# A change to a kernel

A Trainium2 kernel in Tile for eight cores. Each change is traced through the code before it is run; then its result is given, and at the end why.

## The inputs

From the reference program:

~~~python
kernel_name = 'mk_seq_preln_d1_jaxref_r4_d73c2d'
_drawn_inputs = setup_float32
def setup_float32(seed: int=0):
    np.random.seed(seed)
    _w = jnp.asarray
    def _L0_attn_setup():
        import jax, jax.numpy as jnp
        import numpy as np
        D_MODEL = 256
        NUM_HEADS = 16
        B, S = (1, 1024)
        key = jax.random.key(0)
        kx, kq, kk, kv, ko = jax.random.split(key, 5)
        std = (1.0 / D_MODEL) ** 0.5
        def trunc(k):
            return std * jax.random.truncated_normal(k, -3.0, 3.0, (D_MODEL, D_MODEL), dtype=jnp.float32)
        return {'x': jax.random.normal(kx, (B, S, D_MODEL), dtype=jnp.float32), 'W_Q': trunc(kq), 'W_K': trunc(kk), 'W_V': trunc(kv), 'W_O': trunc(ko)}
    _L0_attn_in = _L0_attn_setup()
    def _L0_ffn_setup():
        import jax, jax.numpy as jnp
        import numpy as np
        HIDDEN = 256
        MOE_FF = 128
        SHARED_FF = 704
        NUM_EXPERTS = 16
        TOP_K = 2
        NORM_TOPK = True
        key = jax.random.key(0)
        ks = jax.random.split(key, 8)
        s = 0.02
        return {'layer_input': jax.random.normal(ks[0], (1, 512, HIDDEN), dtype=jnp.float32), 'gate_w': jax.random.normal(ks[1], (NUM_EXPERTS, HIDDEN), dtype=jnp.float32) * s, 'w_gate_up': jax.random.normal(ks[2], (NUM_EXPERTS, HIDDEN, 2 * MOE_FF), dtype=jnp.float32) * s, 'w_down': jax.random.normal(ks[3], (NUM_EXPERTS, MOE_FF, HIDDEN), dtype=jnp.float32) * s, 'shared_w_gate': jax.random.normal(ks[4], (SHARED_FF, HIDDEN), dtype=jnp.float32) * s, 'shared_w_up': jax.random.normal(ks[5], (SHARED_FF, HIDDEN), dtype=jnp.float32) * s, 'shared_w_down': jax.random.normal(ks[6], (HIDDEN, SHARED_FF), dtype=jnp.float32) * s, 'shared_gate_w': jax.random.normal(ks[7], (1, HIDDEN), dtype=jnp.float32) * s}
    _L0_ffn_in = _L0_ffn_setup()
    _d = {'L0_attn_x': _L0_attn_in['x'], 'L0_attn_W_Q': _L0_attn_in['W_Q'], 'L0_attn_W_K': _L0_attn_in['W_K'], 'L0_attn_W_V': _L0_attn_in['W_V'], 'L0_attn_W_O': _L0_attn_in['W_O'], 'L0_ffn_gate_w': _L0_ffn_in['gate_w'], 'L0_ffn_w_gate_up': _L0_ffn_in['w_gate_up'], 'L0_ffn_w_down': _L0_ffn_in['w_down'], 'L0_ffn_shared_w_gate': _L0_ffn_in['shared_w_gate'], 'L0_ffn_shared_w_up': _L0_ffn_in['shared_w_up'], 'L0_ffn_shared_w_down': _L0_ffn_in['shared_w_down'], 'L0_ffn_shared_gate_w': _L0_ffn_in['shared_gate_w']}
    _x0 = _d['L0_attn_x']
    _d['L0_attn_x'] = jax.random.normal(jax.random.fold_in(jax.random.key(0), 1), (8, 512, 256), dtype=_x0.dtype)
    del _x0
    return _d
def setup_float32(seed=0):
    import zlib
    import numpy as np
    out = dict(_drawn_inputs(seed))
    spreads = {}
    factors = {'L0_ffn_gate_w': 7.261,
     'L0_ffn_w_gate_up': 6.734,
     'L0_ffn_w_down': 6.73,
     'L0_ffn_shared_w_gate': 4.117,
     'L0_ffn_shared_w_up': 4.06,
     'L0_ffn_shared_w_down': 4.078,
     'L0_ffn_shared_gate_w': 8.0}
    for name, (base, spread) in spreads.items():
        noise = np.random.default_rng([zlib.crc32(name.encode()), seed]).standard_normal(out[name].shape)
        drawn = base * np.exp(spread * noise) if base else spread * noise
        out[name] = jnp.asarray(drawn.astype(out[name].dtype))
    for name, factor in factors.items():
        out[name] = (out[name] * factor).astype(out[name].dtype)
    return out
def setup_inputs():
    return {k: jnp.asarray(v).astype(jnp.bfloat16) for k, v in setup_float32(0).items()}
~~~

## The kernel

This version passes the check below.

~~~python
from contextlib import ExitStack
import concourse.bass as bass
import concourse.tile as tile
from concourse import mybir
from concourse.masks import make_identity
BF = mybir.dt.bfloat16
HF = mybir.dt.float16
F32 = mybir.dt.float32
ALU = mybir.AluOpType
ACT = mybir.ActivationFunctionType
P = 128
S = 512
D = 256
NT = 4
H = 16
E = 16
FF = 704
FB = 6
EPS = 1e-5
DEN_MIN = 1e-20
DEN_MAX = 1e30
BIG = 3.0e38
SILU_FROM = 2
GUARD = 128
FLAG = (0, 16, 0, 0)
def input_shard_spec():
    return {"L0_attn_x": (("core_a", "core_b", "hbm"), None, None)}
class Kernel:
    def __init__(self, tc, ins, outs, ctx):
        self.tc, self.nc, self.ins, self.out = tc, tc.nc, ins, outs[0]
        self.kept = {}
        self.late = []
        self.redo = False
        self.pool = ctx.enter_context(tc.tile_pool(name="main", bufs=1))
        self.wk = ctx.enter_context(tc.tile_pool(name="work", bufs=2))
        self.dram = ctx.enter_context(tc.tile_pool(name="dram", bufs=1, space=bass.MemoryType.DRAM))
        self.ps = ctx.enter_context(tc.tile_pool(name="ps", bufs=1, space=bass.MemoryType.PSUM))
    def sb(self, shape, dt, name):
        if name not in self.kept:
            self.kept[name] = self.pool.tile(shape, dt, name=name)
        return self.kept[name]
    def gu(self, shape, dt):
        return self.ps.tile(shape, dt, name="gu", bufs=2)
    def one(self, shape, dt):
        return self.ps.tile(shape, dt, name="acc", bufs=1)
    def sc(self, shape, dt):
        return self.ps.tile(shape, dt, name="sc", bufs=4)
    def load(self):
        nc, ins, sb = self.nc, self.ins, self.sb
        self.x = sb([P, NT, D], BF, "x")
        nc.sync.dma_start(out=self.x[:], in_=ins["L0_attn_x"][0].rearrange("(i p) d -> p i d", p=P))
        self.wraw = {}
        for k, eng in (("K", nc.scalar), ("Q", nc.scalar), ("V", nc.sync), ("O", nc.sync)):
            t = sb([P, 2, D], BF, "w" + k)
            eng.dma_start(out=t[:], in_=ins["L0_attn_W_" + k].rearrange("(t p) d -> p t d", p=P))
            self.wraw[k] = t
        self.gw = sb([32, D], BF, "gw")
        nc.vector.memset(self.gw[:], 0.0)
        nc.sync.dma_start(out=self.gw[0:E, :], in_=ins["L0_ffn_gate_w"][:, :])
        nc.sync.dma_start(out=self.gw[E : E + 1, :], in_=ins["L0_ffn_shared_gate_w"][:, :])
        self.sgr = sb([P, FB, D], BF, "sgr")
        self.sur = sb([P, FB, D], BF, "sur")
        for t, k in ((self.sgr, "L0_ffn_shared_w_gate"), (self.sur, "L0_ffn_shared_w_up")):
            nc.sync.dma_start(out=t[:, 0:5, :], in_=ins[k][0:640, :].rearrange("(t p) d -> p t d", p=P))
            nc.sync.dma_start(out=t[0:64, 5, :], in_=ins[k][640:FF, :])
        self.sdr = sb([P, 2, FF], BF, "sdr")
        nc.sync.dma_start(out=self.sdr[:], in_=ins["L0_ffn_shared_w_down"].rearrange("(t p) f -> p t f", p=P))
        self.wgu = sb([P, E, 2, 256], BF, "wgu")
        self.wdn = sb([P, E, D], BF, "wdn")
        for q in range(4):
            for e in range(4 * q, 4 * q + 4, 2):
                nc.sync.dma_start(
                    out=self.wgu[:, e : e + 2],
                    in_=ins["L0_ffn_w_gate_up"][e : e + 2].rearrange("e (k p) f -> p e k f", p=P),
                )
            nc.sync.dma_start(
                out=self.wdn[:, 4 * q : 4 * q + 4],
                in_=ins["L0_ffn_w_down"][4 * q : 4 * q + 4].rearrange("e f d -> f e d"),
            )
    def warm(self, n):
        nc = self.nc
        if not hasattr(self, "z"):
            self.z = self.sb([P, 256], BF, "warm")
            nc.vector.memset(self.z[:], 0.0)
        pm = self.ps.tile([P, D], F32, name="acc", bufs=1)
        for _ in range(n):
            nc.tensor.matmul(pm[:], lhsT=self.z[:, 0:P], rhs=self.z[:], start=True, stop=True)
    def constants(self):
        nc, sb = self.nc, self.sb
        self.ident = sb([P, P], BF, "ident")
        make_identity(nc, self.ident[:])
        self.idh = sb([P, P], HF, "idh")
        nc.vector.tensor_copy(self.idh[:], self.ident[:])
        nc.vector.memset(sb([P, 1], BF, "one")[:], 1.0)
        self.mhalf = sb([P, NT], F32, "mhalf")
        nc.vector.memset(self.mhalf[:], -0.5)
        self.eps = sb([P, NT], F32, "eps")
        nc.vector.memset(self.eps[:], EPS)
        self.wqT = sb([P, 2, H, 32], BF, "wqT")
        self.wkT = sb([P, 2, H, 32], BF, "wkT")
        nc.vector.memset(self.wqT[:], 0.0)
        nc.vector.memset(self.wkT[:], 0.0)
        self.vaug = sb([P, NT, H, 17], HF, "vaug")
        nc.vector.memset(self.vaug[:, :, :, 16:17], 1.0)
        self.causal = sb([P, P], BF, "causal")
        nc.gpsimd.memset(self.causal[:], 1.0)
        nc.gpsimd.affine_select(
            out=self.causal[:], in_=self.causal[:], pattern=[[1, P]],
            compare_op=ALU.is_ge, fill=0.0, base=0, channel_multiplier=-1,
        )
        self.sgT = sb([P, 2, FB * P], BF, "sgT")
        self.suT = sb([P, 2, FB * P], BF, "suT")
        self.sdT = sb([P, FB, D], BF, "sdT")
        for t in (self.sgT, self.suT):
            nc.gpsimd.memset(t[:, :, FF:], 0.0)
        nc.gpsimd.memset(self.sdT[64:P, FB - 1, :], 0.0)
        self.rep = [sb([P, 8], F32, f"rep{p}") for p in range(NT)]
        for p in range(NT):
            nc.gpsimd.memset(self.rep[p][:], BIG)
    def stats(self, x, n, tag, between=None):
        nc = self.nc
        st = self.wk.tile([P, n, 6], F32, name=tag + "st")
        mv = self.wk.tile([P, n, 2], F32, name=tag + "mv")
        rs = self.wk.tile([P, n], F32, name=tag + "rs")
        for i in range(n):
            nc.vector.bn_stats(out=st[:, i, :], in_=x[:, i, :])
            if between and i == 1:
                between()
        for i in range(n):
            nc.vector.bn_aggr(out=mv[:, i, :], in_=st[:, i, :])
        nc.gpsimd.tensor_tensor(out=rs[:], in0=mv[:, :, 1], in1=self.eps[:, 0:n], op=ALU.add)
        nc.gpsimd.tensor_tensor(out=rs[:], in0=rs[:], in1=self.mhalf[:, 0:n], op=ALU.pow)
        return mv, rs
    def transposes(self, pt, pieces, ident=None):
        ident = ident or self.ident
        for i, src in pieces:
            r, c = src.shape
            self.nc.tensor.transpose(pt[0:c, i, 0:r], src, ident[0:r, 0:r])
    def ln1(self):
        sb, nc = self.sb, self.nc
        self.stat = [None] * NT
        self.xn = sb([P, NT, D], HF, "xn")
        for lo, hi in ((0, 1), (1, NT)):
            mv, rs = self.stats(self.x[:, lo:hi], hi - lo, f"ln1{lo}", (lambda: self.norm1(0)) if lo else None)
            for i in range(lo, hi):
                self.stat[i] = (mv[:, i - lo, 0:1], rs[:, i - lo : i - lo + 1])
        self.wvT = sb([P, 2, D], BF, "wvT")
        self.woT = sb([P, 2, D], BF, "woT")
        self.qT = [sb([P, 4, P], HF, f"qT{t}") for t in range(NT)]
        self.kT = [sb([P, 4, P], HF, f"kT{t}") for t in range(NT)]
    def norm1(self, t):
        self.nc.vector.tensor_scalar(
            out=self.xn[:, t, :], in0=self.x[:, t, :], scalar1=self.stat[t][0], scalar2=self.stat[t][1],
            op0=ALU.subtract, op1=ALU.mult,
        )
    def qkv_weights(self, k, alloc):
        nc, w = self.nc, self.wraw[k]
        pt = alloc([P, 8, P], BF)
        self.transposes(pt, [(2 * dk + o, w[:, o, dk * P : (dk + 1) * P]) for dk in range(2) for o in range(2)])
        yield
        if k in "QK":
            dst = self.wqT if k == "Q" else self.wkT
            for dk in range(2):
                nc.scalar.copy(
                    dst[:, dk, :, 0:16], pt[:, 2 * dk : 2 * dk + 2, :].rearrange("p t (h e) -> p (t h) e", e=16)
                )
        else:
            dst = self.wvT if k == "V" else self.woT
            nc.scalar.copy(dst[:].rearrange("p a b -> p (a b)"), pt[:, 0:4, :].rearrange("p a b -> p (a b)"))
        yield
    def qkv(self, t):
        nc, xn = self.nc, self.xn
        pt = self.sc([P, 8, P], HF)
        self.transposes(pt, [(dk, xn[:, t, dk * P : (dk + 1) * P]) for dk in range(2)], self.idh)
        yield
        xnT = self.wk.tile([P, 2, P], HF, name="xnT", bufs=4)
        (nc.scalar.copy if t >= 2 else nc.vector.tensor_copy)(xnT[:], pt[:, 0:2, :])
        yield
        for wT, dst in ((self.wkT, self.kT), (self.wqT, self.qT)):
            pm = self.sc([P, 4, P], F32)
            for g in range(4):
                for dk in range(2):
                    nc.tensor.matmul(
                        pm[:, g, :], lhsT=wT[:, dk, 4 * g : 4 * g + 4, :].rearrange("p h e -> p (h e)"),
                        rhs=xnT[:, dk, :], start=dk == 0, stop=dk == 1,
                    )
            if dst is self.qT or t == 1:
                nc.scalar.copy(dst[t][:], pm[:])
            else:
                nc.vector.tensor_copy(dst[t][:], pm[:])
        pm = self.sc([P, S], F32)
        for dk in range(2):
            nc.tensor.matmul(
                pm[:, 0:D], lhsT=xnT[:, dk, :], rhs=self.wvT[:, dk, :], start=dk == 0, stop=dk == 1,
            )
        nc.scalar.copy(self.vaug[:, t, :, 0:16], pm[:, 0:D].rearrange("p (h e) -> p h e", e=16))
        yield
    def gate_weights(self):
        nc = self.nc
        self.gwT = self.sb([P, 2, 32], BF, "gwT")
        pt = self.gu([P, 8, P], BF)
        self.transposes(pt, [(dk, self.gw[:, dk * P : (dk + 1) * P]) for dk in range(2)])
        yield
        nc.vector.tensor_copy(self.gwT[:], pt[:, 0:2, 0:32])
        yield
    def up_weights(self, src, dst, dk):
        pt = self.gu([P, 8, P], BF)
        self.transposes(pt, [(f, src[0 : P if f < 5 else 64, f, dk * P : (dk + 1) * P]) for f in range(FB)])
        yield
        self.nc.vector.tensor_copy(dst[:, dk, 0:FF], pt[:].rearrange("p a b -> p (a b)")[:, 0:FF])
        yield
    def down_weights(self, f0):
        nc = self.nc
        pt = self.gu([P, 8, P], BF)
        self.transposes(
            pt,
            [
                ((f - f0) * 2 + t, self.sdr[:, t, f * P : f * P + (P if f < 5 else 64)])
                for f in range(f0, f0 + 3) for t in range(2)
            ],
        )
        yield
        n = 3 if f0 == 0 else 2
        nc.vector.tensor_copy(
            self.sdT[:, f0 : f0 + n, :].rearrange("p f d -> p (f d)"),
            pt[:, 0 : 2 * n, :].rearrange("p a b -> p (a b)"),
        )
        if f0:
            nc.vector.tensor_copy(self.sdT[0:64, 5, :], pt[0:64, 4:6, :].rearrange("p a b -> p (a b)"))
        yield
    GS = (4, 2, 1, 1)
    def scores(self, p, m):
        nc = self.nc
        nb, gs = p + 1, self.GS[p]
        scs = [self.sc([P, gs, nb, P], F32) for _ in range(4)]
        for gi in range(gs):
            for kt in range(nb):
                for j in range(4):
                    r = slice(32 * j, 32 * j + 32)
                    nc.tensor.matmul(
                        scs[j][:, gi, kt, :], lhsT=self.kT[kt][r, m * gs + gi, :], rhs=self.qT[p][r, m * gs + gi, :],
                        start=True, stop=True,
                    )
        self.pr[p, m] = self.wk.tile([P, 4, gs, nb, P], BF, name="pr", bufs=3)
        self.scs = scs
    def exps(self, p, m, js):
        nc, pr, gs = self.nc, self.pr[p, m], self.GS[p]
        for j in js:
            nc.scalar.activation(out=pr[:, j], in_=self.scs[j][:], func=ACT.Exp, scale=0.25)
            if p == 0:
                nc.vector.tensor_tensor(
                    out=pr[:, j, :, p, :], in0=pr[:, j, :, p, :],
                    in1=self.causal[:].unsqueeze(1).to_broadcast([P, gs, P]), op=ALU.mult,
                )
    def mask(self, p, m, j):
        pr = self.pr[p, m]
        self.nc.gpsimd.affine_select(
            out=pr[:, j : j + 2, :, p, :], in_=pr[:, j : j + 2, :, p, :], pattern=[[0, 2], [0, self.GS[p]], [1, P]],
            compare_op=ALU.is_ge, fill=0.0, base=0, channel_multiplier=-1,
        )
    def values(self, p, m):
        nc = self.nc
        nb, gs = p + 1, self.GS[p]
        if m == 0:
            self.py[p] = self.ps.tile([P, H, 17], F32, name="py", bufs=1)
        py = self.py[p]
        pr = self.pr[p, m]
        for j in range(4):
            for gi in range(gs):
                h = 4 * (m * gs + gi) + j
                for kt in range(nb):
                    nc.tensor.matmul(
                        py[:, h, :], lhsT=pr[:, j, gi, kt, :], rhs=self.vaug[:, kt, h, :],
                        start=m == 0 and j == 0 and gi == 0 and kt == 0, stop=kt == nb - 1, skip_group_check=True,
                    )
    def safe(self, p, py):
        nc = self.nc
        ok = self.wk.tile([P, H], F32, name="ok")
        nc.vector.tensor_scalar(out=ok[:], in0=py[:, :, 16], scalar1=DEN_MAX, scalar2=None, op0=ALU.is_le)
        nc.vector.scalar_tensor_tensor(
            out=self.sb([P, NT, H], BF, "flags")[:, p, :], in0=py[:, :, 16], scalar=DEN_MIN, in1=ok[:],
            op0=ALU.is_ge, op1=ALU.mult,
        )
    def count_safe(self, every):
        nc = self.nc
        pf = self.sc([1, 8], F32)
        nc.tensor.matmul(pf[:], lhsT=self.sb([P, 1], BF, "one")[:], rhs=every[:, :, D], start=True, stop=True)
        yield
        self.count = self.sb([1, 1], mybir.dt.int32, "count")
        nc.vector.tensor_reduce(out=self.count[:], in_=pf[:], axis=mybir.AxisListType.X, op=ALU.min)
        yield
    def subtract_max(self):
        nc, wk = self.nc, self.wk
        kb = self.sb([P, 4], F32, "kb")
        kc = self.sb([P, 1], F32, "kc")
        nc.gpsimd.memset(kb[:], 0.0)
        nc.gpsimd.affine_select(
            out=kb[:], in_=kb[:], pattern=[[-32, 4]], compare_op=ALU.not_equal, fill=64.0, base=-16,
            channel_multiplier=1,
        )
        nc.vector.tensor_reduce(out=kc[:], in_=kb[:], axis=mybir.AxisListType.X, op=ALU.add)
        fut = self.sb([P, P], F32, "future")
        nc.gpsimd.memset(fut[:], 0.0)
        nc.gpsimd.affine_select(
            out=fut[:], in_=fut[:], pattern=[[-1, P]], compare_op=ALU.is_ge, fill=-BIG, base=0, channel_multiplier=1,
        )
        for p in range(NT):
            nb = p + 1
            mm = wk.tile([P, 4, 4, 32], HF, name="mm")
            nc.vector.memset(mm[:], 0.0)
            for g in range(4):
                for j in range(4):
                    r = slice(32 * j, 32 * j + 32)
                    sc = self.sc([P, nb, P], F32)
                    for kt in range(nb):
                        nc.tensor.matmul(
                            sc[:, kt, :], lhsT=self.qT[p][r, g, :], rhs=self.kT[kt][r, g, :], start=True, stop=True
                        )
                    dg = wk.tile([P, P], F32, name="dg")
                    mx = wk.tile([P, 2], F32, name="mx")
                    nc.vector.tensor_tensor(out=dg[:], in0=sc[:, p, :], in1=fut[:], op=ALU.add)
                    nc.vector.tensor_reduce(out=mx[:, 0:1], in_=dg[:], axis=mybir.AxisListType.X, op=ALU.max)
                    if p:
                        nc.vector.tensor_reduce(
                            out=mx[:, 1:2], in_=sc[:, 0:p, :], axis=mybir.AxisListType.XY, op=ALU.max
                        )
                        nc.vector.tensor_tensor(out=mx[:, 0:1], in0=mx[:, 0:1], in1=mx[:, 1:2], op=ALU.max)
                    nc.vector.tensor_scalar(
                        out=mm[:, g, j, 16:17], in0=mx[:, 0:1], scalar1=-1.0 / 64, scalar2=None, op0=ALU.mult
                    )
            pt = self.sc([P, 4, P], HF)
            self.transposes(
                pt, [(g, mm[:, g].rearrange("p a b -> p (a b)")) for g in range(4)], self.idh
            )
            nc.vector.tensor_tensor(out=self.qT[p][:], in0=self.qT[p][:], in1=pt[:], op=ALU.add)
        for t in range(NT):
            nc.vector.tensor_scalar(
                out=self.kT[t][:], in0=self.kT[t][:], scalar1=kc[:], scalar2=None, op0=ALU.add
            )
    def once_more(self, send, store):
        self.redo = True
        self.subtract_max()
        for p in range(NT):
            for m in range(4 // self.GS[p]):
                self.scores(p, m)
                self.exps(p, m, range(4))
                if p:
                    self.mask(p, m, 0)
                    self.mask(p, m, 2)
                self.values(p, m)
            for _ in self.chain(p):
                pass
            for u in range(len(self.UNITS)):
                self.gate(p, u)
                self.up(p, u)
                self.flush()
                self.down(p, u, 0)
                self.down(p, u, 1)
            send(p)
        for p in range(NT):
            store(p)
        self.redo = False
    def chain(self, p):
        nc, wk = self.nc, self.wk
        py = self.py[p]
        alloc = self.one if p == 0 else self.sc
        if not self.redo and p < NT - 1:
            self.safe(p, py)
        rd = wk.tile([P, H], F32, name="rd")
        nc.vector.reciprocal(out=rd[:], in_=py[:, :, 16])
        yn = wk.tile([P, H, 16], HF, name="yn")
        nc.vector.tensor_tensor(
            out=yn[:], in0=py[:, :, 0:16], in1=rd[:].unsqueeze(2).to_broadcast([P, H, 16]), op=ALU.mult
        )
        yield
        yf = yn[:].rearrange("p h e -> p (h e)")
        pt = alloc([P, 4, P], HF)
        self.transposes(pt, [(dk, yf[:, dk * P : (dk + 1) * P]) for dk in range(2)], self.idh)
        yield
        yT = wk.tile([P, 2, P], HF, name="yT")
        nc.vector.tensor_copy(yT[:], pt[:, 0:2, :])
        yield
        po = alloc([P, D], F32)
        for g in range(2):
            nc.tensor.matmul(po[:], lhsT=yT[:, g, :], rhs=self.woT[:, g, :], start=g == 0, stop=g == 1)
        yield
        x1 = self.sb([P, 1, D], F32, f"x1_{p}")
        nc.vector.tensor_tensor(out=x1[:, 0, :], in0=po[:], in1=self.x[:, p, :], op=ALU.add)
        mv, rs = self.stats(x1, 1, "ln2")
        yield
        xh = wk.tile([P, D], HF, name="xh")
        nc.vector.tensor_scalar(
            out=xh[:], in0=x1[:, 0, :], scalar1=mv[:, 0, 0:1], scalar2=rs[:, 0:1], op0=ALU.subtract, op1=ALU.mult
        )
        yield
        pt = alloc([P, 4, P], HF)
        self.transposes(pt, [(dk, xh[:, dk * P : (dk + 1) * P]) for dk in range(2)], self.idh)
        yield
        xT = self.sb([P, 2, P], HF, f"xT_{p}")
        nc.vector.tensor_copy(xT[:], pt[:, 0:2, :])
        w2 = self.sb([P, 2], F32, f"w2_{p}")
        cB = self.sb([P, E, P], BF, f"cB_{p}")
        self.st[p] = (x1, xT, w2, cB)
        yield
        pl = alloc([P, 32], F32)
        for i in range(2):
            nc.tensor.matmul(pl[:], lhsT=xT[:, i, :], rhs=self.gwT[:, i, :], start=i == 0, stop=i == 1)
        yield
        lg = wk.tile([P, 32], F32, name="lg")
        top = wk.tile([P, 8], F32, name="top")
        mr = wk.tile([P, E], F32, name="mr")
        th = wk.tile([P, 2], F32, name="th")
        tn = wk.tile([P, 1], F32, name="tn")
        m1 = wk.tile([P, E], F32, name="m1")
        cb = wk.tile([P, E], BF, name="cb")
        f = 0.5 if p < SILU_FROM else 1.0
        nc.vector.tensor_copy(lg[:], pl[:])
        nc.vector.max(out=top[:], in_=lg[:, 0:E])
        nc.vector.tensor_tensor(out=lg[:, E + 1 : E + 2], in0=top[:, 1:2], in1=top[:, 0:1], op=ALU.subtract)
        nc.scalar.activation(out=th[:], in_=lg[:, E : E + 2], func=ACT.Tanh, scale=0.5)
        nc.vector.tensor_copy(self.rep[p][:, 0:2], top[:, 0:2])
        nc.vector.match_replace(out=mr[:], in_to_replace=self.rep[p][:], in_values=lg[:, 0:E], imm_value=-BIG)
        yield
        nc.vector.tensor_scalar(
            out=w2[:], in0=th[:], scalar1=0.5 * f, scalar2=0.5 * f, op0=ALU.mult, op1=ALU.add
        )
        nc.vector.tensor_scalar(out=tn[:], in0=th[:, 1:2], scalar1=-f, scalar2=None, op0=ALU.mult)
        nc.vector.tensor_scalar(
            out=mr[:], in0=mr[:], scalar1=-BIG, scalar2=w2[:, 1:2], op0=ALU.is_equal, op1=ALU.mult
        )
        nc.vector.tensor_scalar(
            out=m1[:], in0=lg[:, 0:E], scalar1=top[:, 0:1], scalar2=tn[:, 0:1], op0=ALU.is_equal, op1=ALU.mult
        )
        nc.vector.tensor_tensor(out=cb[:], in0=mr[:], in1=m1[:], op=ALU.add)
        yield
        if p == 0:
            pb = self.sc([P, 4, P], F32)
            for e in range(4):
                nc.tensor.matmul(
                    pb[:, e, :], lhsT=cb[:, e : e + 1].to_broadcast([P, P]), rhs=self.ident[:], start=True, stop=True
                )
            nc.scalar.copy(cB[:, 0:4, :], pb[:])
        e0 = 0 if p else 4
        pc = alloc([P, 4, P], BF)
        self.transposes(pc, [(0, cb[:])])
        yield
        cT = wk.tile([E, P], BF, name="cT")
        nc.vector.tensor_copy(cT[:], pc[0:E, 0, :])
        if f"cd_{p}" not in self.kept:
            self.kept[f"cd_{p}"] = self.dram.tile([E, P], BF, name=f"cd_{p}")
        cd = self.kept[f"cd_{p}"]
        nc.sync.dma_start(out=cd[:], in_=cT[:])
        nc.sync.dma_start(out=cB[:, e0:], in_=cd[e0:].partition_broadcast(P))
        yield
    UNITS = [("s", 0, 3), ("s", 3, 3)] + [("e", e, 4) for e in range(0, E, 4)]
    def up_mm(self, p, u, gi, part=None):
        kind, b, n = self.UNITS[u]
        xT = self.st[p][1]
        ps = (self.sc if p >= SILU_FROM and u % 2 else self.gu)([P, 4, P], F32)
        for i in part or range(n):
            for dk in range(2):
                if kind == "s":
                    w = (self.sgT, self.suT)[gi][:, dk, (b + i) * P : (b + i + 1) * P]
                else:
                    w = self.wgu[:, b + i, dk, gi * P : (gi + 1) * P]
                self.nc.tensor.matmul(ps[:, i, :], lhsT=w, rhs=xT[:, dk, :], start=dk == 0, stop=dk == 1)
        return ps
    def gate(self, p, u):
        kind, b, n = self.UNITS[u]
        g = self.up_mm(p, u, 0)
        t = self.wk.tile([P, 4, P], BF, name="t", bufs=4)
        if p < SILU_FROM:
            tg = self.wk.tile([P, 4, P], HF, name="tg", bufs=2)
            self.nc.scalar.activation(out=tg[:, 0:n], in_=g[:, 0:n], func=ACT.Tanh, scale=0.5)
            self.nc.vector.scalar_tensor_tensor(
                out=t[:, 0:n], in0=tg[:, 0:n], scalar=1.0, in1=g[:, 0:n], op0=ALU.add, op1=ALU.mult
            )
        else:
            self.nc.scalar.activation(out=t[:, 0:n], in_=g[:, 0:n], func=ACT.Silu)
        if kind == "e" and p == NT - 1:
            tc = self.wk.tile([P, 4, P], BF, name="tc", bufs=3)
            self.nc.vector.tensor_tensor(out=tc[:], in0=t[:], in1=self.st[p][3][:, b : b + 4, :], op=ALU.mult)
            t = tc
        self.t[p, u] = t
    def up(self, p, u):
        nc = self.nc
        kind, b, n = self.UNITS[u]
        t = self.t[p, u]
        if p == NT - 1 and u == len(self.UNITS) - 1:
            self.h[p, u] = h = [self.wk.tile([P, 2, P], BF, name=f"h{i}", bufs=1) for i in range(2)]
            for i in range(2):
                ups = self.up_mm(p, u, 1, range(2 * i, 2 * i + 2))
                nc.vector.tensor_tensor(
                    out=h[i][:], in0=ups[:, 2 * i : 2 * i + 2], in1=t[:, 2 * i : 2 * i + 2], op=ALU.mult
                )
            return
        ups = self.up_mm(p, u, 1)
        h = self.wk.tile([P, 4, P], BF, name="h", bufs=4)
        self.h[p, u] = h
        if kind == "s" or p == NT - 1:
            nc.vector.tensor_tensor(out=h[:, 0:n], in0=ups[:, 0:n], in1=t[:, 0:n], op=ALU.mult)
            return
        cu = self.wk.tile([P, 4, P], BF, name="cu", bufs=3)
        nc.vector.tensor_tensor(out=cu[:], in0=ups[:], in1=self.st[p][3][:, b : b + 4, :], op=ALU.mult)
        self.late.append((h, t, cu))
    def flush(self):
        for h, t, cu in self.late:
            for i in (0, 2):
                self.nc.gpsimd.tensor_tensor(
                    out=h[:, i : i + 2], in0=t[:, i : i + 2], in1=cu[:, i : i + 2], op=ALU.mult
                )
        self.late = []
    def down(self, p, u, half):
        nc, wk = self.nc, self.wk
        x1, xT, w2, cB = self.st[p]
        kind, b, m = self.UNITS[u]
        h = self.h[p, u]
        if b == 0 and half == 0:
            self.acc = self.ps.tile([P, D], F32, name="py" if p >= 2 and kind == "s" else "acc", bufs=1)
        acc = self.acc
        n = FB if kind == "s" else E
        for i in (range(0, 2), range(2, m))[half]:
            wd = self.sdT[:, b + i, :] if kind == "s" else self.wdn[:, b + i, :]
            hi = h[i // 2][:, i % 2, :] if isinstance(h, list) else h[:, i, :]
            nc.tensor.matmul(acc[:], lhsT=hi, rhs=wd, start=b + i == 0, stop=b + i == n - 1)
        if half == 1 and kind == "s" and b + m == FB:
            self.r = self.sb([P, D], F32, f"r{p % 2}")
            nc.vector.scalar_tensor_tensor(
                out=self.r[:], in0=acc[:], scalar=w2[:, 0:1], in1=x1[:, 0, :], op0=ALU.mult, op1=ALU.add
            )
        if half == 1 and kind == "e" and b + m == E:
            ob = self.ob[p] = self.sb([P, D + FLAG[p]], BF, f"ob_{p}")
            nc.vector.tensor_tensor(out=ob[:, 0:D], in0=acc[:], in1=self.r[:], op=ALU.add)
def kernel(tc, ins, outs):
    nc = tc.nc
    with ExitStack() as ctx:
        k = Kernel(tc, ins, outs, ctx)
        k.py, k.st, k.ob, k.pr, k.h, k.t = {}, {}, {}, {}, {}, {}
        every = [k.sb([P, 8, D + FLAG[p % NT]], BF, f"every_{p}") for p in range(2 * NT)]
        cc = ctx.enter_context(
            tc.collective(replica_groups=[list(range(8))], shared_outs=[e[:] for e in every], sems=2 * NT)
        )
        ctx.enter_context(tc.manual_schedule())
        k.warm(18)
        k.load()
        k.constants()
        nc.vector.memset(k.sb([P, D + FLAG[1]], BF, "ob_1")[:], 0.0)
        k.ln1()
        gens = {}
        def go(name):
            if name not in gens:
                kind, i = name[:-1], name[-1]
                gens[name] = {
                    "w": lambda: k.qkv_weights(i, k.sc if i == "V" else k.gu),
                    "q": lambda: k.qkv(int(i)),
                    "gw": lambda: k.gate_weights(),
                    "sg": lambda: k.up_weights(k.sgr, k.sgT, int(i)),
                    "su": lambda: k.up_weights(k.sur, k.suT, int(i)),
                    "sd": lambda: k.down_weights(3 * int(i)),
                    "c": lambda: k.chain(int(i)),
                    "k": lambda: k.count_safe(every[1]),
                }[kind]()
            next(gens[name])
        def do(text):
            for w in text.split():
                if w == "W":
                    k.warm(4)
                elif w == "S":
                    k.safe(3, k.py[3])
                elif w == "F":
                    fl = k.sb([P, D + FLAG[1]], BF, "ob_1")
                    nc.vector.tensor_reduce(
                        out=fl[:, D : D + 1], in_=k.sb([P, NT, H], BF, "flags")[:], axis=mybir.AxisListType.XY, op=ALU.min
                    )
                elif w[0] in "ABEMn":
                    {
                        "A": k.scores,
                        "B": k.values,
                        "E": lambda p, m, j=None: k.exps(p, m, range(4) if j is None else (j, j + 1)),
                        "M": k.mask,
                        "n": k.norm1,
                    }[w[0]](*(int(i) for i in w[1:]))
                else:
                    go(w)
        incs = {}
        def send(i):
            incs[i] = cc.remote_dma_broadcast_einops(
                every[i][:], k.ob[i % NT][:], remote_sem=cc.sems[i], repeat="R p f -> S p R f"
            )
        def store(i):
            p = i % NT
            cc.wait_inc(cc.sems[i], incs[i], acquire=[every[i][:]])
            nc.sync.dma_start(
                out=k.out[:, p * P : (p + 1) * P, :].rearrange("r p d -> p r d"), in_=every[i][:, :, 0:D]
            )
        do("wK wK wQ wQ q0 wV q0 wV gw0 gw0 n1 q0 q1 q1 wO wO A00 E00 n2 n3 q1 sg0 sg1 B00")
        do("c0 sg0 A10 E10 W c0 c0 sg1 c0 su0 su1 M100 M102 c0 su0 A11 E11 su1 sd0 c0 c0 sd0 B10 c0 sd1 c0 M110 M112 sd1")
        NU = 6
        N = 2 * NU * NT
        LAG = 4
        pre, side, post = ({n: [] for n in range(-4, N + 9)} for _ in range(3))
        side[0] += ["q2", "q3", "q2", "q3", "c0", "B11"]
        pre[1] += ["c0"]
        side[1] += ["q2"]
        side[2] += ["c0", "q3"]
        pre[3] += ["c0"]
        for p, start, gap in ((2, 4, 2), (3, 12, 3)):
            for m in range(4):
                n = start + gap * m
                side[n] += [f"A{p}{m}", f"E{p}{m}0"]
                pre[n + 1] += [f"E{p}{m}2", f"M{p}{m}0"]
                pre[n + gap - 1].append(f"M{p}{m}2")
                side[n + 3].append(f"B{p}{m}")
        steps = (pre, side, pre, side, pre, side, side, pre, side, pre, side, side, pre)
        for p, when in (
            (1, [2, 3, 4, 5, 6, 6, 7, 8, 9, 10, 10, 11, 12]),
            (2, [14, 14, 15, 16, 17, 17, 19, 20, 20, 21, 21, 22, 23]),
            (3, [25, 26, 27, 27, 28, 28, 29, 30, 30, 31, 31, 32, 33]),
        ):
            for where, n in zip(steps, when):
                where[n].append(f"c{p}")
        pre[25].append("S")
        pre[26].append("F")
        side[42].append("k0")
        pre[43].append("k0")
        sent = []
        for n in range(N + LAG):
            do(" ".join(pre[n]))
            k.flush()
            if n >= LAG:
                p, u = divmod((n - LAG) // 2, NU)
                k.down(p, u, (n - LAG) % 2)
                if u == NU - 1 and (n - LAG) % 2:
                    send(p)
                    sent.append((n, p))
            if sent and (n >= sent[0][0] + 6 or n == N + LAG - 1):
                store(sent.pop(0)[1])
            if n < N:
                p, u = divmod(n // 2, NU)
                (k.up if n % 2 else k.gate)(p, u)
            do(" ".join(side[n]))
            do(" ".join(post[n]))
        count = nc.values_load(
            k.count[0:1, 0:1], min_val=0, max_val=P, skip_runtime_bounds_check_because="a count of partitions, only compared"
        )
        with tc.If(count < GUARD):
            k.once_more(lambda p: send(NT + p), lambda p: store(NT + p))
~~~

## The check

Each version is built for the chip and then run in the instruction-level simulator with its race detector on. The run must end, and the outputs must be finite and agree with the reference within bounds. A version can fail by a data race, a semaphore race, a deadlock, NaN or inf, wrong values, a read of memory that it has not written, or a refusal by the build. The simulator fills memory that was never written with NaN and refuses most reads of bytes that still belong to an earlier tile. Tile gives a tile its slot at its first write; tiles of one tag take their slots in the order in which the code first writes them, while other ready work may be reordered; a deadlock over slots is found when the kernel is built.

## Change 1, to the kernel above

~~~diff
--- before.py
+++ after.py
@@ -598,27 +598,25 @@
         NU = 6
         N = 2 * NU * NT
         LAG = 4
-        pre, side, post = ({n: [] for n in range(-4, N + 9)} for _ in range(3))
+        pre, mid, side = ({n: [] for n in range(N + LAG)} for _ in range(3))
         side[0] += ["q2", "q3", "q2", "q3", "c0", "B11"]
         pre[1] += ["c0"]
         side[1] += ["q2"]
-        side[2] += ["c0", "q3"]
+        side[2] += ["c0"]
         pre[3] += ["c0"]
-        for p, start, gap in ((2, 4, 2), (3, 12, 3)):
-            for m in range(4):
-                n = start + gap * m
+        side[3] += ["q3"]
+        for p, halves in ((2, (4, 6, 8, 10)), (3, (12, 16, 18, 22))):
+            for m, n in enumerate(halves):
                 side[n] += [f"A{p}{m}", f"E{p}{m}0"]
-                pre[n + 1] += [f"E{p}{m}2", f"M{p}{m}0"]
-                pre[n + gap - 1].append(f"M{p}{m}2")
+                pre[n + 1] += [f"E{p}{m}2", f"M{p}{m}0", f"M{p}{m}2"]
                 side[n + 3].append(f"B{p}{m}")
-        steps = (pre, side, pre, side, pre, side, side, pre, side, pre, side, side, pre)
         for p, when in (
-            (1, [2, 3, 4, 5, 6, 6, 7, 8, 9, 10, 10, 11, 12]),
-            (2, [14, 14, 15, 16, 17, 17, 19, 20, 20, 21, 21, 22, 23]),
-            (3, [25, 26, 27, 27, 28, 28, 29, 30, 30, 31, 31, 32, 33]),
+            (1, "p2 s3 p4 s5 p6 s6 m8 p9 s9 p10 s10 m12 p13"),
+            (2, "p14 s14 p15 s15 p16 s16 s17 p18 s19 p20 s20 s21 p22"),
+            (3, "p26 s27 p28 s28 p29 s29 s30 p31 s31 p32 s32 s33 p34"),
         ):
-            for where, n in zip(steps, when):
-                where[n].append(f"c{p}")
+            for w in when.split():
+                {"p": pre, "s": side, "m": mid}[w[0]][int(w[1:])].append(f"c{p}")
         pre[25].append("S")
         pre[26].append("F")
         side[42].append("k0")
@@ -638,8 +636,7 @@
             if n < N:
                 p, u = divmod(n // 2, NU)
                 (k.up if n % 2 else k.gate)(p, u)
-            do(" ".join(side[n]))
-            do(" ".join(post[n]))
+            do(" ".join(mid[n] + side[n]))
         count = nc.values_load(
             k.count[0:1, 0:1], min_val=0, max_val=P, skip_runtime_bounds_check_because="a count of partitions, only compared"
         )
~~~

### Trace

1. The diff, hunk by hunk.
 - `pre, mid, side` replace `pre, side, post`; the keys become 0..N+LAG-1 = 0..51.
 - The third `q3` moves from `side[2]` to `side[3]`. It touches the `sc` tag, `kT[3]`, `qT[3]` and `vaug[:, 3]`.
 - Scores start at n = 4, 6, 8, 10 for p=2 (unchanged) and at 12, 16, 18, 22 for p=3 (was 12, 15, 18, 21). This touches `sc`, `pr` and `py`.
 - `M{p}{m}2` now always sits in `pre[n + 1]`.
 - `B{p}{m}` stays at `side[n + 3]`, so it moves with n.
 - The chain steps of p = 1, 2, 3 come from strings naming pre, side or mid. This touches `sc`, `x1_p`, `xT_p`, `cB_p` and `cd_p`.
 - The loop tail runs `mid[n] + side[n]` after gate or up.
 - `pre[25].append("S")`, `pre[26].append("F")` and the two `k0` entries stay as they were.

2. Keys. The highest index used is 43 (`pre[43]`), and the lists reach 51. Index -4 was never read by `range(N + LAG)`. No KeyError arises.

3. Generator counts. `chain` has 13 yields. The three strings hold 13 words each (p=1 from p2 to p13, p=2 from p14 to p22, p=3 from p26 to p34), so no StopIteration occurs. Chain 0 makes nine calls in the opening text and then runs at `side[0]`, `pre[1]`, `side[2]` and `pre[3]`, which totals 13. `qkv` has three yields: q2 runs twice in `side[0]` and once in `side[1]`; q3 runs twice in `side[0]` and once in `side[3]`.

4. Is `kT[3]` or `vaug[:, 3]` read before the moved q3? The first p=3 scores are at n=12 and the first B for p=3 is at `side[15]`. A20 at `side[4]` needs only tiles 0 to 2. Both reads come well after `side[3]`.

5. Are the results of the chains in place for gate and up? `self.st[p] = (x1, xT, w2, cB)` is step 8: `pre[9]`, `pre[18]` and `pre[31]`. `gate(p, 0)` runs at n = 12, 24 and 36. `cB` is filled in step 13: `pre[13]`, `pre[22]`, `pre[34]`. For p=1 its first reader is up of u=2 at n=17, for p=2 at n=29, and for p=3 gate of u=2 at n=40. All writes precede the reads.

6. Masks. For m at n, the exps j=0,1 run in `side[n]` and j=2,3 in `pre[n + 1]` before both masks; B is at `side[n + 3]`. `mask(p, m, 0)` covers j=0,1 and `mask(p, m, 2)` covers j=2,3, so each mask follows its exps and precedes B in the text.

7. `pr` has three slots. For p=3 the tiles open at n = 12, 16, 18, 22 and are last read at 15, 19, 21, 25. For p=2 they open at 4, 6, 8, 10 and are last read at 7, 9, 11, 13. At most two or three live together (18 opens while 16 is live). No wait for a reader further down the same queue arises.

8. `sc` has four slots, and `scores` takes all four. Does the mid placement block? At n=8, `mid[8]` is chain 1 step 7, whose transposes write an `sc` tile read by `nc.vector.tensor_copy(xT[:], pt[:, 0:2, :])` in `pre[9]`. A22 in `side[8]` then needs that slot for its fourth tile. TensorE waits there for a VectorE copy, and that copy needs only the earlier transposes and earlier VectorE work. In `pre[9]` the E222 and masks ahead of it are on ScalarE and GpSimd. The edge runs from TensorE to VectorE and back to nothing, so there is no cycle. `mid[12]` with A30 and the `cT` copy in `pre[13]` has the same shape. At n=22 the step-12 tile from `side[21]` is read in `pre[22]`, ahead of A33.

9. `py` has one slot. Its p=2 tile is complete at `side[13]` (B23 at 10+3) and is read by chain 2 step 1 at `pre[14]`. The p=3 tile opens at `side[15]` with B30, after those reads. The p=2 shared `acc` under the name `py` first appears at n = 24+4 = 28, after chain 3 step 1 at `pre[26]`.

10. Does every reader of the p=3 `py` follow its last writer? The writers are B30 at 15, B31 at 19, B32 at 21 and B33 at 22+3 = `side[25]`. With `GS[3] = 1`, `h = 4 * (m * gs + gi) + j` gives B33 heads 12 to 15. Chain 3 step 1 is at `pre[26]`, which follows. The other reader is "S" at `pre[25]`, running `k.safe(3, k.py[3])`. `do(" ".join(pre[25]))` comes before `mid[25] + side[25]` in the same trip. Before the change B33 stood at 21+3 = `side[24]`, one trip ahead of S.

11. So S now precedes B33 in the code. `safe` reads `in0=py[:, :, 16]` over all 16 heads, twice: once for `ok` and once for `flags`. Heads 0 to 11 are written by B30 to B32; column 16 of heads 12 to 15 has not been written in this tile. Might the `start` on the first matmul of m=0 cover them? The Trainium skill's PSUM page says that flag clears written bits, not data, and that unwritten bytes keep their old contents. Those bytes still hold the p=2 tile's denominators.

12. Can an inserted wait repair the order? Dependencies follow the order in which instructions are traced. B33 traced after S makes a write-after-read edge: B33 waits for S, and S waits only for B30 to B32. Reordering could not carry B33 ahead of S either. The read of an earlier tile's bytes therefore happens on every schedule.

13. Remaining places. "F" at `pre[26]` reads all `flags` after S wrote plane 3, so only S itself is wrong. The sends, stores and semaphore counts are untouched. `k0` at 42 follows the store sequence: p=1 is sent at n=27 and stored at 33.

14. Weighing. The slot pressure at n=8 and n=12 is a delay without a cycle. The moved B33 leaves S reading four heads' denominators that still belong to the p=2 tile, and the simulator refuses such a read. This is certain and is met at trip 25, before any output is compared. The forecast is a failure by a read of another tile's data.

Verdict before the run: it reads memory that it has not written, or goes out of bounds (chance of passing: 3 in 100).

### Result

The version read memory that it had not written, or went out of bounds.

~~~text
concourse.bass_interp.WorkerFailure: Worker process crashed during simulation: 3 (exit code 1), 4 (exit code 1), 6 (exit code 1), 7 (exit code 1)
Worker 3 raised RuntimeError: Attempt to read data for psum tensor py_1106 (id: 95) accessed memory that's potentially conflicting with
- py_821 (line 265, id: 69)
(The other workers' errors are in this exception's `raised`, and on stderr.)
~~~

## Trying a fix

Step 11 found it: S at pre[25] reads the denominators of tile py_1106, the p=3 py, before B33 in side[25] writes heads 12 to 15, whose bytes still belong to py_821, the p=2 tile. S must follow B33 and precede F.

~~~diff
--- before.py
+++ after.py
@@ -618,5 +618,5 @@
             for w in when.split():
                 {"p": pre, "s": side, "m": mid}[w[0]][int(w[1:])].append(f"c{p}")
-        pre[25].append("S")
+        side[25].append("S")
         pre[26].append("F")
         side[42].append("k0")
~~~

B33 is already in side[25] when S is appended, so all 16 heads are written before S reads them. F at pre[26] still follows S and precedes send(1) at n=27, and the next py tile opens only at n=28. VectorE now waits in S for B33, as chain 3 would at pre[26] anyway, so no cycle is added and no slot count changes. The main remaining risk is a race later in the run that the early stop hid. Chance of passing: 94 in 100.

The patched version passed the check.

The run confirms that with S behind B33 in `side[25]` the whole version passes; the patched version was not run on a chip. The patch cures the fault: S now judges the p=3 denominators of all 16 heads. It adds only the wait that this read needs and gives up no part of the change. The moved `q3`, the new score starts and the chain placements passed together, so none is proven alone.

## Why change 1 failed

The deciding rule is the check's own: most reads of bytes that still belong to an earlier tile are refused, and this one was. Tile orders accesses as the code traces them, so a write traced after S only waits behind it. Before the change the last p=3 scores stood at 21, which put B33 in `side[24]`, one trip ahead of S.

A chip would be affected too (not run). The Trainium skill's PSUM page says the start flag clears bits, not data, so S would judge p=2's denominators for four heads. Overflow or underflow in those p=3 heads could then miss the `once_more` fallback. With denominators in range, the output would likely be unchanged.

The trace in hindsight. Steps 10 to 12 decided it and hold: the trip of B33 against that of S, the four heads it alone writes, and the lack of any wait that could put the write first. The patched version keeps every other line of the change and passes. That bears out the trace's view of the `sc` slots at n=8 and n=12 in step 8, the moved `q3` in step 4 and the chain placements in step 5, as far as the build and the simulator check them together. The trace named no second fault, and the run showed none.

To carry over. When a schedule table moves a writer of a tile, recompute the trip and list it falls in. Then check that each reader of the bytes it writes, including one placed by a separate fixed index, still comes after it in the order the code writes them.
